# A change to a kernel

A Trainium2 kernel in raw Bass. Each change is traced through the code before it is run; then its result is given, and at the end why.

## The inputs

From the reference program:

~~~python
kernel_name = 'mk_flamingo_gated_d2_seqx_r8_daa9d4'
~~~

The reference program's inputs, by name, type and shape:

~~~text
x: float32 [16, 64, 256]
ctx_2048: float32 [16, 64, 256]
g_xattn: float32 [2]
g_ffn: float32 [2]
L0_xattn_ln_w: float32 [256]
L0_xattn_ln_b: float32 [256]
L0_xattn_wq: float32 [2048, 256]
L0_xattn_wq_scale: float32 []
L0_xattn_q_in_scale: float32 [256]
L0_xattn_wqx: float32 [2048, 256]
L0_xattn_wqx_scale: float32 []
L0_xattn_qx_in_scale: float32 [256]
L0_xattn_wk: float32 [1024, 256]
L0_xattn_wk_scale: float32 []
L0_xattn_k_in_scale: float32 [256]
L0_xattn_wv: float32 [1024, 256]
L0_xattn_wv_scale: float32 []
L0_xattn_v_in_scale: float32 [256]
L0_xattn_w_kv_x: float32 [2048, 256]
L0_xattn_qln_w: float32 [128]
L0_xattn_qln_b: float32 [128]
L0_xattn_kln_w: float32 [128]
L0_xattn_kln_b: float32 [128]
L0_xattn_qxln_w: float32 [128]
L0_xattn_qxln_b: float32 [128]
L0_xattn_kxln_w: float32 [128]
L0_xattn_kxln_b: float32 [128]
L0_xattn_wproj: float32 [256, 4096]
L0_xattn_proj_w_scale: float32 []
L0_xattn_proj_in_scale: float32 []
L0_xattn_proj_smooth: float32 [4096]
L0_ffn_router_w: float32 [32, 256]
L0_ffn_w_gate: float32 [32, 256, 96]
L0_ffn_w_up: float32 [32, 256, 96]
L0_ffn_w_down: float32 [32, 96, 256]
L1_xattn_gamma: float32 []
L1_ffn_gate_W_packed: int32 [2048, 128]
L1_ffn_gate_scales: float32 [2048, 8]
L1_ffn_up_W_packed: int32 [2048, 128]
L1_ffn_up_scales: float32 [2048, 8]
L1_ffn_down_W_packed: int32 [256, 1024]
L1_ffn_down_scales: float32 [256, 64]
~~~

## The kernel

This version passes the check below. Parts that the changes do not touch are left out, as marked.

~~~python
from contextlib import ExitStack
import numpy as np
import concourse.bass as bass
from concourse import mybir
ALU = mybir.AluOpType
ACT = mybir.ActivationFunctionType
AX = mybir.AxisListType
F32 = mybir.dt.float32
F32R = mybir.dt.float32r
BF16 = mybir.dt.bfloat16
U16 = mybir.dt.uint16
FP8 = mybir.dt.float8e4
I32 = mybir.dt.int32
P = 128
BATCH, SEQ, HID = 16, 64, 256
TOKENS = BATCH * SEQ
TILES = TOKENS // P
# ... lines 18 to 20 left out
EPS = 1e-5
FP8_MAX = 448.0
V_LNW, V_LNB, V_IN, V_HLN, V_SMOOTH, V_SCALAR = 0, 2, 4, 12, 20, 52
S_WQ, S_WQX, S_WK, S_WV, S_PW, S_PI, S_GX0, S_GX1, S_GF0, S_GF1, S_GAMMA = range(V_SCALAR, V_SCALAR + 11)
N_VEC = V_SCALAR + 11
EXPERTS, EXPERT_ROWS = 32, 96
STEPS = 8
class Core:
    pass
def row_stats(nc, dve, x, stats, mv, stats_out, s0, ready=None):
    for f in range(2):
        for n in range(4 * f, 4 * f + 4):
            if ready is not None:
                dve.wait_ge(*ready(n))
            nc.vector.bn_stats(stats[:, n, :], x[:, n, :]).then_inc(stats_out, 1)
        for n in range(4 * f, 4 * f + 4):
            dve.wait_ge(stats_out, s0 + 4 * f + n + 1)
            nc.vector.bn_aggr(mv[:, n, :], stats[:, n, :]).then_inc(stats_out, 1)
def row_rstd(nc, pool, mv, rstd, half_neg, stats_in, s0, chain, c0):
    for f in range(2):
        cols = slice(4 * f, 4 * f + 4)
        pool.wait_ge(stats_in, s0 + 8 * f + 8)
        nc.gpsimd.tensor_scalar(rstd[:, cols], mv[:, cols, 1], 1.0, EPS, ALU.mult, ALU.add).then_inc(chain, 1)
        pool.wait_ge(chain, c0 + 2 * f + 1)
        nc.gpsimd.tensor_tensor(rstd[:, cols], rstd[:, cols], half_neg[:, cols], ALU.pow).then_inc(chain, 1)
def row_scale(nc, dve, x, h, mv, rstd, rstd_in, d0, done):
    for n in range(TILES):
        if n % 4 == 0:
            dve.wait_ge(rstd_in, d0 + 2 * (n // 4) + 2)
        nc.vector.tensor_scalar(h[:, n, :], x[:, n, :], mv[:, n, 0:1], rstd[:, n:n + 1],
                                ALU.subtract, ALU.mult).then_inc(done, 1)
def round_to_fp8(nc, chain, y, e, out):
    chain(nc.vector.tensor_scalar(y, y, -FP8_MAX, FP8_MAX, ALU.max, ALU.min))
    chain(nc.vector.tensor_scalar(e.bitcast(U16), y.bitcast(U16), 0x7F80, None, ALU.bitwise_and))
    chain(nc.vector.tensor_scalar(e, e, 2.0 ** -6, 24.0, ALU.max, ALU.mult))
    chain(nc.vector.tensor_tensor(y, y, e, ALU.add))
    chain(nc.vector.tensor_tensor(out, y, e, ALU.subtract))
def gated_attention(nc, k, a):
    x, ident, centre, vec, ps = k.x, k.ident, k.centre, k.vec, k.ps
    with ExitStack() as st:
        sb = lambda name, shape, dt: st.enter_context(nc.sbuf_tensor(name, shape, dt))
        sem = lambda name: st.enter_context(nc.semaphore(name))
        c_rows = sb("c_rows", [P, TILES, HID], F32)
        h_rows = sb("h_rows", [P, TILES, HID], F32)
        stats = sb("stats", [P, TILES, 6], F32)
        mv = sb("mv", [P, TILES, 2], F32)
        row_std = sb("row_std", [P, TILES], F32)
        r_in = sb("r_in", [P, 8], F32)
        lnT = sb("lnT", [P, 512], F32)
        scaled16 = sb("scaled16", [P, 2, 4, 512], BF16)
        power16 = sb("power16", [P, 4, 512], BF16)
        xq = sb("xq", [P, 4, CH, TOKENS], F32R)
        ctx_hi = sb("ctx_hi", [P, CH, TOKENS], F32R)
        ctx_lo = sb("ctx_lo", [P, CH, TOKENS], F32R)
        w_scale = sb("w_scale", [P, 4 * CH], F32)
        r_smooth = sb("r_smooth", [P, 2, HEADS], F32)
        NB = 8
        w_rows = sb("w_rows", [P, NB, HID], F32)
        wp_rows = sb("wp_rows", [P, CH, 2, HPG * HD], F32)
        wt_hi = sb("wt_hi", [P, 2, CH, NB * P], F32R)
        wt_lo = sb("wt_lo", [P, 2, CH, NB * P], F32R)
        wp_hi = sb("wp_hi", [P, 2 * HPG, HID], F32R)
        wp_lo = sb("wp_lo", [P, 2 * HPG, HID], F32R)
        qT = sb("qT", [P, 2, BATCH, HPG, SEQ], F32)
        kT = sb("kT", [P, 2, TOKENS], F32)
        v_rows = sb("v_rows", [P, TILES, 2 * HD], F32)
        qn = sb("qn", [P, 2, 6, HD], F32)
        square = sb("square", [P, 6, HD], BF16)
        sumsq = sb("sumsq", [P, 2, 6], F32)
        rstd = sb("rstd6", [P, 2, 6], F32)
        mx = sb("mx", [P, 2, 8], F32)
        total = sb("total", [P, 2, 8], F32)
        probs = sb("probs", [P, 2, 8, SEQ], F32)
        pT = sb("pT", [P, 4, 2, P], F32)
        y16, e16 = scaled16[:, 0, 0:HPG], power16[:, 0:HPG]
        catq = sb("catq", [P, 2, HPG, 512], F32R)
        acc = sb("acc", [P, TILES, HID], F32)
        names = ("x_in0", "x_in1", "c_in", "v_in", "ident_in", "centre_in", "stats_done", "row_std_done", "row_normed", "c_turned", "c_high",
                 "c_low", "params_ready", "rows_turned", "affine_done", "scaled", "x_round", "quantised",
                 "w_in", "wp_in", "wt_ready", "wt_hi_done", "wt_lo_done", "wp_ready", "wp_hi_done", "wp_lo_done",
# ... lines 101 to 107 stand in the diff
        ROW_BANKS = (0, 1, 6, 7)
        def later(n):
            return not isinstance(n, int) or n > 0
        def all_steps(eng, step):
            step(0, 0, 0, attend=False, output=False)
            step(0, 0, 1, output=False)
            with eng.Fori(1, GROUPS - 1, 2) as g:
                step(g, 1, 0)
                step(g, 1, 1)
                step(g + 1, 0, 0)
                step(g + 1, 0, 1)
            step(GROUPS - 1, 1, 0, more=False)
            step(GROUPS - 1, 1, 1, more=False)
        @block.sync
        def _(sp):
            def load_rows(g):
                if later(4 * g):
                    sp.wait_ge(s["wt_ready"], 4 * g)
                for j, name in enumerate(("wq", "wqx")):
                    src = a[name].rearrange("(g h d) i -> g d h i", h=HPG, d=HD)
                    sp.dma_start(w_rows[:, HPG * j:HPG * j + HPG, :], src[g]).then_inc(s["w_in"], 16)
                for j, (name, part) in enumerate((("wk", 0), ("w_kv_x", 0), ("w_kv_x", 1), ("wv", 0))):
                    src = a[name].rearrange("(r g d) i -> r g d i", g=GROUPS, d=HD)[part]
                    sp.dma_start(w_rows[:, 4 + j, :], src[g]).then_inc(s["w_in"], 16)
            def load_output_rows(g):
                if later(2 * g):
                    sp.wait_ge(s["wp_ready"], 2 * g)
                for att in range(2):
                    src = a["wproj"].rearrange("(c o) (t g f) -> t g o c f", o=P, t=2, g=GROUPS)[att]
                    sp.dma_start(wp_rows[:, :, att, :], src[g]).then_inc(s["wp_in"], 16)
            x_rows = a["x"].rearrange("b s d -> (b s) d").rearrange("(n p) d -> p n d", p=P)
            for f in range(2):
                sp.dma_start(x[:, 4 * f:4 * f + 4, :], x_rows[:, 4 * f:4 * f + 4, :]).then_inc(s[f"x_in{f}"], 16)
            sp.dma_start(ident[:], a["ident"]).then_inc(s["ident_in"], 16)
            sp.dma_start(c_rows[:], a["ctx"].rearrange("b s d -> (b s) d").rearrange("(n p) d -> p n d", p=P)).then_inc(s["c_in"], 16)
            load_rows(0)
            load_output_rows(0)
            load_rows(1)
            with sp.Fori(1, GROUPS - 1) as g:
                load_output_rows(g)
                load_rows(g + 1)
            load_output_rows(GROUPS - 1)
        @block.tensor
        def _(pe):
            mm = nc.tensor.matmul
            def turn_weights(g, j, bank):
                if j == 0:
                    pe.wait_ge(s["w_in"], 96 * g + 96)
                c, half = divmod(j, 2)
                for b in range(4):
                    blk = 4 * half + b
                    last = mm(ps[:, bank, b * P:b * P + P], w_rows[:, blk, c * P:c * P + P],
                              centre[:] if blk < 6 else ident[:], start=True, stop=True)
                last.then_inc(s["wt_ready"], 1)
            def turn_output_weights(g, att, bank):
                if att == 0:
                    pe.wait_ge(s["wp_in"], 32 * g + 32)
                for h in range(HPG):
                    for c in range(CH):
                        last = nc.tensor.transpose(ps[:, bank, (h * CH + c) * P:(h * CH + c) * P + P],
                                                   wp_rows[:, c, att, h * HD:h * HD + HD], ident[:])
                last.then_inc(s["wp_ready"], 1)
            def project(h, half, i, par):
                first, tokens = PROJ + 2 * (i % 2), slice((4 * half + i) * P, (4 * half + i) * P + P)
                if later(4 * h + i - 1):
                    pe.wait_ge(s["tq_copied"], 4 * h + i - 1)
                    pe.wait_ge(s["tk_copied"], 4 * h + i - 1)
                for bank, col, n, kind, wcol in ((0, 0, 256, 0, 0), (0, 256, 256, 1, 256), (1, 0, 128, 2, 512),
                                                 (1, 128, 256, None, 640), (1, 384, 128, 3, 896)):
                    if kind is None:
                        terms = [(ctx_hi, wt_hi[:, par]), (ctx_hi, wt_lo[:, par]), (ctx_lo, wt_hi[:, par])]
                    else:
                        terms = [(xq[:, kind], wt_hi[:, par]), (xq[:, kind], wt_lo[:, par])]
                    steps = [(c, l, w) for c in range(CH) for l, w in terms]
                    for j, (c, left, w) in enumerate(steps):
                        last = mm(ps[:, first + bank, col:col + n], left[:, c, tokens], w[:, c, wcol:wcol + n],
                                  start=(j == 0), stop=(j == len(steps) - 1))
                last.then_inc(s["proj_ready"], 1)
            def turn_tile(h, i):
                pe.wait_ge(s["normed"], 4 * h + i + 1)
# ... lines 188 to 210 left out
            def values(u, half, r):
                pe.wait_ge(s["pt_copied"], 4 * u + 2 * r + 2)
                if r == 0:
                    pe.wait_ge(s["v_copied"], 4 * u + 4)
                    if later(2 * u):
                        pe.wait_ge(s["out_added"], 2 * u)
# ... lines 217 to 225 left out
            def outputs(v, g):
                pe.wait_ge(s["catq_ready"], 2 * v + 2)
                pe.wait_ge(s["wp_lo_done"], 2 * g + 2)
                for j in range(2):
# ... lines 230 to 236 left out
                    last.then_inc(s["out_ready"], 1)
# ... lines 238 to 314 left out
            pe.wait_ge(s["setup"], 1)
# ... lines 316 to 359 left out
                t = 4 * half + i
                act.wait_ge(s["tk_ready"], 4 * h + i + 1)
                for r in range(2):
                    last = nc.scalar.activation(kT[:, r, t * P:t * P + P], ps[:, PROJ + 2 * (i % 2) + 1, r * P:r * P + P],
                                                ACT.Identity, bias=vec[:, V_HLN + 5 + 2 * r:V_HLN + 6 + 2 * r],
                                                scale=vec[:, V_HLN + 4 + 2 * r:V_HLN + 5 + 2 * r])
                last.then_inc(s["tk_copied"], 1)
            def exponent(u, r):
                act.wait_ge(s["shifted"], 2 * u + r + 1)
                nc.scalar.activation(probs[:, r], probs[:, r], ACT.Exp, scale=float(HD) ** -0.5).then_inc(s["exp_done"], 1)
            def probs_out(u, r):
                act.wait_ge(s["pt_ready"], 2 * u + r + 1)
                if not (isinstance(u, int) and u == 0 and r == 0):
                    act.wait_ge(s["pv_ready"], 4 * u + 2 * r)
                for b in range(2):
                    rows = slice(64 * b, 64 * b + 64)
                    nc.scalar.copy(pT[rows, :, b, :], ps[rows, PT_BANK, :].rearrange("p (q m) -> p q m", q=4)
                                   ).then_inc(s["pt_copied"], 1)
            def step(g, par, half, attend=True, output=True, more=True):
                h = 2 * g + half
                u = h - 1
                def piece(n, bank):
                    if half == 0 or n == 0:
                        if more:
                            weights_high(g + 1, 1 - par, 3 * half + n, bank)
                    else:
                        output_weights_high(g, n - 1, bank)
                squares(h, half, 0)
                if attend:
                    exponent(u, 0)
                squares(h, half, 1)
                keys(h, half, 0)
                if attend:
                    exponent(u, 1)
                piece(0, PT_BANK)
                keys(h, half, 1)
                if attend:
                    probs_out(u, 0)
                squares(h, half, 2)
                piece(1, PT_BANK)
                squares(h, half, 3)
                keys(h, half, 2)
                if attend:
                    probs_out(u, 1)
                piece(2, S_BANK)
                keys(h, half, 3)
            act.dma_start(vec[:], a["vec"]).then_inc(s["v_in"], 16)
            act.dma_start(centre[:], a["centre"]).then_inc(s["centre_in"], 16)
            act.wait_ge(s["v_in"], 16)
            nc.scalar.activation(k.gain[:, :], vec[:, S_GX0:S_GF1 + 1], ACT.Tanh)
            for j in range(2 * CH):
                half, c = divmod(j, CH)
                act.wait_ge(s["c_turned"], j + 1)
                nc.scalar.copy(ctx_hi[:, c, half * 512:half * 512 + 512], ps[:, j, :]).then_inc(s["c_high"], 1)
            act.wait_ge(s["params_ready"], 6)
            for j in range(4):
                weights_high(0, 0, j, 4 + j)
            for j in range(2 * CH):
                half, c = divmod(j, CH)
                act.wait_ge(s["rows_turned"], j + 1)
                if j > 0:
                    act.wait_ge(s["scaled"], 4 * j)
                nc.scalar.activation(lnT[:], ps[:, ROW_BANKS[j], :], ACT.Identity, bias=vec[:, V_LNB + c:V_LNB + c + 1],
                                     scale=vec[:, V_LNW + c:V_LNW + c + 1]).then_inc(s["affine_done"], 1)
                act.wait_ge(s["affine_done"], j + 1)
                if j >= 2:
                    act.wait_ge(s["quantised"], j - 1)
                for t in range(4):
                    nc.scalar.activation(scaled16[:, j % 2, t, :], lnT[:], ACT.Copy, scale=r_in[:, CH * t + c:CH * t + c + 1]
                                         ).then_inc(s["scaled"], 1)
            all_steps(act, step)
            u = 2 * GROUPS - 1
            exponent(u, 0)
            exponent(u, 1)
            probs_out(u, 0)
            probs_out(u, 1)
        @block.gpsimd
        def _(pool):
            nc.gpsimd.memset(k.eps[:], EPS)
            nc.gpsimd.memset(k.half_neg[:], -0.5).then_inc(s["row_std_done"], 1)
# ... lines 440 to 445 stand in the diff
                pool.wait_ge(s["sq_done"], n + 1)
                if later(n - 1):
                    pool.wait_ge(s["normed"], n - 1)
                nc.gpsimd.tensor_tensor(rstd[:, i % 2, :], sumsq[:, i % 2, :], k.eps[:, 0:6], ALU.add
                                        ).then_inc(s["rstd_step"], 1)
                pool.wait_ge(s["rstd_step"], n + 1)
                nc.gpsimd.tensor_tensor(rstd[:, i % 2, :], rstd[:, i % 2, :], k.half_neg[:, 0:6], ALU.pow
                                        ).then_inc(s["rstd_ready"], 1)
            def normalise_probs(u, r):
                pool.wait_ge(s["rtotal_done"], 2 * u + r + 1)
                nc.gpsimd.tensor_tensor(probs[:, r], probs[:, r], total[:, r, :].unsqueeze(2).broadcast_to([P, 8, SEQ]),
                                        ALU.mult).then_inc(s["probs_ready"], 1)
            def step(g, par, half, attend=True, output=True, more=True):
                h = 2 * g + half
                rstd_of(h, 0)
                if attend:
                    normalise_probs(h - 1, 0)
                rstd_of(h, 1)
                if attend:
                    normalise_probs(h - 1, 1)
                rstd_of(h, 2)
                rstd_of(h, 3)
            all_steps(pool, step)
            u = 2 * GROUPS - 1
            normalise_probs(u, 0)
            normalise_probs(u, 1)
        @block.vector
        def _(dve):
            def quantise_rows(j):
                half, c = divmod(j, CH)
                n = [0]
                def chain(ins):
                    n[0] += 1
                    if n[0] == 5:
                        ins.then_inc(s["quantised"], 1)
                    else:
                        ins.then_inc(s["x_round"], 1)
                        dve.wait_ge(s["x_round"], 4 * j + n[0])
                dve.wait_ge(s["scaled"], 4 * j + 4)
                if j > 0:
                    dve.wait_ge(s["quantised"], j)
                round_to_fp8(nc, chain, scaled16[:, j % 2], power16[:], xq[:, :, c, half * 512:half * 512 + 512])
            def weights_low(g, par, j, bank):
                c, half = divmod(j, 2)
                dve.wait_ge(s["wt_hi_done"], 4 * g + j + 1)
                for col, n, scale in SCALED[half]:
                    cols = slice(half * 512 + col, half * 512 + col + n)
                    dst, high, src = wt_lo[:, par, c, cols], wt_hi[:, par, c, cols].bitcast(F32), ps[:, bank, col:col + n]
                    if scale is None:
                        last = nc.vector.tensor_tensor(dst, src, high, ALU.subtract)
                    else:
                        last = nc.vector.scalar_tensor_tensor(dst, src, w_scale[:, scale + c:scale + c + 1], high,
                                                              ALU.mult, ALU.subtract)
                last.then_inc(s["wt_lo_done"], 1)
            def output_weights_low(g, j, bank):
                dve.wait_ge(s["wp_hi_done"], 2 * g + j + 1)
                nc.vector.tensor_tensor(wp_lo[:, HPG * j:HPG * j + HPG, :].rearrange("p h o -> p (h o)"), ps[:, bank, :],
                                        wp_hi[:, HPG * j:HPG * j + HPG, :].rearrange("p h o -> p (h o)").bitcast(F32),
                                        ALU.subtract).then_inc(s["wp_lo_done"], 1)
            def normalise(h, i):
                n = 4 * h + i
                dve.wait_ge(s["rstd_ready"], n + 1)
                if later(n - 1):
                    dve.wait_ge(s["tk_ready"], n - 1)
                bank = PROJ + 2 * (i % 2)
                nc.vector.tensor_tensor(qn[:, i % 2, 0:4, :], ps[:, bank, :].rearrange("p (h d) -> p h d", h=4),
                                        rstd[:, i % 2, 0:4].unsqueeze(2).broadcast_to([P, 4, HD]), ALU.mult)
                dve.wait_ge(s["v_copied"], n + 1)
                nc.vector.tensor_tensor(qn[:, i % 2, 4:6, :], ps[:, bank + 1, 0:256].rearrange("p (h d) -> p h d", h=2),
                                        rstd[:, i % 2, 4:6].unsqueeze(2).broadcast_to([P, 2, HD]), ALU.mult
                                        ).then_inc(s["normed"], 1)
            def queries(h, half, i):
                t = 4 * half + i
                dve.wait_ge(s["tq_ready"], 4 * h + i + 1)
                for r in range(2):
                    last = nc.vector.tensor_scalar(qT[:, r, 2 * t:2 * t + 2].rearrange("p b h s -> p h b s"),
                                                   ps[:, PROJ + 2 * (i % 2), 256 * r:256 * r + 256].rearrange("p (h b s) -> p h b s", h=HPG, b=2),
                                                   vec[:, V_HLN + 2 * r:V_HLN + 2 * r + 1],
                                                   vec[:, V_HLN + 2 * r + 1:V_HLN + 2 * r + 2], ALU.mult, ALU.add)
                last.then_inc(s["tq_copied"], 1)
            def shift(u, r):
                dve.wait_ge(s["scores_ready"], 2 * u + r + 1)
                scores = ps[:, S_BANK, :].rearrange("p (b t) -> p b t", b=8)
                nc.vector.tensor_reduce(mx[:, r, :], scores, AX.X, ALU.max).then_inc(s["max_done"], 1)
                dve.wait_ge(s["max_done"], 2 * u + r + 1)
                if not (isinstance(u, int) and u == 0):
                    dve.wait_ge(s["pt_ready"], 2 * u + r - 1)
                nc.vector.tensor_tensor(probs[:, r], scores, mx[:, r, :].unsqueeze(2).broadcast_to([P, 8, SEQ]),
                                        ALU.subtract).then_inc(s["shifted"], 1)
            def totals(u, r):
                dve.wait_ge(s["exp_done"], 2 * u + r + 1)
                nc.vector.tensor_reduce(total[:, r, :], probs[:, r], AX.X, ALU.add).then_inc(s["total_done"], 1)
                dve.wait_ge(s["total_done"], 2 * u + r + 1)
                nc.vector.reciprocal(total[:, r, :], total[:, r, :]).then_inc(s["rtotal_done"], 1)
            def take(u, g, r):
                if later(2 * u + r):
                    dve.wait_ge(s["catq_ready"], 2 * u + r)
                for j in range(2):
                    dve.wait_ge(s["pv_ready"], 4 * u + 2 * r + j + 1)
                    dst = y16[:, :, j * 256:j * 256 + 256].rearrange("p h (b s) -> p b h s", b=4)
                    src = ps[:, CAT_BANK + j, :].rearrange("p (b h s) -> p b h s", b=4, h=HPG)
                    for h in range(HPG):
                        factor = r_smooth[:, r, bass.ds(2 * g + h, 1)] if not isinstance(g, int) else r_smooth[:, r, 2 * g + h:2 * g + h + 1]
                        last = nc.vector.tensor_scalar(dst[:, :, h, :], src[:, :, h, :], factor, None, ALU.mult)
                    last.then_inc(s["cat_taken"], 1)
            def quantise(u, r):
                dve.wait_ge(s["cat_taken"], 4 * u + 2 * r + 2)
                if later(2 * u):
                    dve.wait_ge(s["out_ready"], 2 * u)
                steps = [0]
                def chain(ins):
                    steps[0] += 1
                    if steps[0] == 5:
                        ins.then_inc(s["catq_ready"], 1)
                    else:
                        ins.then_inc(s["round_step"], 1)
                        dve.wait_ge(s["round_step"], 4 * (2 * u + r) + steps[0])
                round_to_fp8(nc, chain, y16, e16, catq[:, r])
            def add_outputs(v, half):
                for j in range(2):
                    dve.wait_ge(s["out_ready"], 2 * v + j + 1)
                    rows = acc[:, 4 * half + 2 * j:4 * half + 2 * j + 2, :].rearrange("p t o -> p (t o)")
                    nc.vector.tensor_tensor(rows, rows, ps[:, CAT_BANK + j, :], ALU.add).then_inc(s["out_added"], 1)
            def step(g, par, half, attend=True, output=True, more=True):
                h = 2 * g + half
                u, ug = h - 1, (g if half else g - 1)
                def piece(n, bank):
                    if half == 0 or n == 0:
                        if more:
                            weights_low(g + 1, 1 - par, 3 * half + n, bank)
                    else:
                        output_weights_low(g, n - 1, bank)
                if attend:
                    shift(u, 0)
                normalise(h, 0)
                if attend:
                    totals(u, 0)
                queries(h, half, 0)
                if output:
                    quantise(u - 1, 1)
                if attend:
                    shift(u, 1)
                normalise(h, 1)
                if attend:
                    totals(u, 1)
                piece(0, PT_BANK)
                if output:
                    add_outputs(u - 1, half)
                queries(h, half, 1)
                if attend:
# ... lines 596 to 607 stand in the diff
                if attend:
                    take(u, ug, 1)
                queries(h, half, 3)
            row_stats(nc, dve, x, stats, mv, s["stats_done"], 0, ready=lambda n: (s[f"x_in{n // 4}"], 16))
            dve.wait_ge(s["v_in"], 16)
            nc.vector.reciprocal(r_in[:], vec[:, V_IN:V_IN + 8]).then_inc(s["params_ready"], 1)
            nc.vector.reciprocal(r_smooth[:], vec[:, V_SMOOTH:V_SMOOTH + 2 * HEADS].rearrange("p (a h) -> p a h", a=2)
                                 ).then_inc(s["params_ready"], 1)
            for t in range(4):
                nc.vector.tensor_scalar(w_scale[:, CH * t:CH * t + CH], vec[:, V_IN + CH * t:V_IN + CH * t + CH],
# ... lines 618 to 624 stand in the diff
                dve.wait_ge(s["c_high"], j + 1)
                nc.vector.tensor_tensor(ctx_lo[:, c, cols], ps[:, j, :], ctx_hi[:, c, cols].bitcast(F32), ALU.subtract
                                        ).then_inc(s["c_low"], 1)
            row_scale(nc, dve, h_rows, h_rows, mv, row_std, s["row_std_done"], 5, s["row_normed"])
            dve.wait_ge(s["params_ready"], 6)
            for j in range(4):
# ... lines 631 to 636 stand in the diff
            totals(u, 0)
            quantise(u - 1, 1)
            shift(u, 1)
            totals(u, 1)
            add_outputs(u - 1, 0)
            take(u, GROUPS - 1, 0)
            quantise(u, 0)
            take(u, GROUPS - 1, 1)
            quantise(u, 1)
# ... lines 646 to 652 stand in the diff
def turn_normalised(nc, k, name, interleaved):
    x, ident, ps = k.x, k.ident, k.ps
    with ExitStack() as st:
        sb = lambda n, shape, dt: st.enter_context(nc.sbuf_tensor(name + n, shape, dt))
        sem = lambda n: st.enter_context(nc.semaphore(name + n))
        h = sb("h", [P, TILES, HID], F32)
        stats = sb("stats", [P, TILES, 6], F32)
        mv = sb("mv", [P, TILES, 2], F32)
        rstd = sb("rstd", [P, TILES], F32)
        stats_done, rstd_step, normed, turned, high = [sem(n) for n in ("stats_done", "rstd_step", "normed", "turned", "high")]
        block = st.enter_context(nc.Block())
        @block.gpsimd
        def _(pool):
            row_rstd(nc, pool, mv, rstd, k.half_neg, stats_done, 0, rstd_step, 0)
        @block.vector
        def _(dve):
            row_stats(nc, dve, x, stats, mv, stats_done, 0)
            row_scale(nc, dve, x, h, mv, rstd, rstd_step, 0, normed)
            for j in range(2 * CH):
                c, half = divmod(j, 2)
                cols = slice(half * 512, half * 512 + 512)
                dve.wait_ge(high, j + 1)
                nc.vector.tensor_tensor(k.hT_lo[:, c, cols], ps[:, j, :], k.hT_hi[:, c, cols].bitcast(F32), ALU.subtract)
        @block.tensor
        def _(pe):
            pe.wait_ge(normed, TILES)
            for j in range(2 * CH):
                c, half = divmod(j, 2)
                for t in range(4):
                    rows = h[:, half * 4 + t, :]
                    src = rows.rearrange("p (j c) -> p c j", c=CH)[:, c, :] if interleaved else rows[:, c * P:c * P + P]
                    last = nc.tensor.transpose(ps[:, j, t * P:t * P + P], src, ident[:])
                last.then_inc(turned, 1)
        @block.scalar
        def _(act):
            for j in range(2 * CH):
                c, half = divmod(j, 2)
                act.wait_ge(turned, j + 1)
                nc.scalar.copy(k.hT_hi[:, c, half * 512:half * 512 + 512], ps[:, j, :]).then_inc(high, 1)
def route(nc, k, a):
    E, K = EXPERTS, 8
    ps, ident = k.ps, k.ident
    with ExitStack() as st:
        sb = lambda n, shape, dt: st.enter_context(nc.sbuf_tensor("route_" + n, shape, dt))
        sem = lambda n: st.enter_context(nc.semaphore("route_" + n))
        r_rows = sb("r_rows", [P, CH, E], F32)
        r_hi = sb("r_hi", [P, CH, E], F32R)
        r_lo = sb("r_lo", [P, CH, E], F32R)
        ident16 = sb("ident16", [P, P], BF16)
        probs = sb("probs", [P, TILES, E], F32)
        rest = sb("rest", [P, TILES, E], F32)
        parts = sb("parts", [P, TILES, 3, E], BF16)
        col = sb("col", [P, TILES], F32)
        top = sb("top", [P, TILES, K], F32)
        r_in, split, logits_ready, shifted, exp_done, step, parts_ready, turned, copied = [
            sem(n) for n in ("r_in", "split", "logits_ready", "shifted", "exp_done", "step", "parts_ready", "turned", "copied")]
        block = st.enter_context(nc.Block())
        logits = ps[:, 0, 0:TILES * E].rearrange("p (n e) -> p n e", e=E)
        over = lambda v: v.unsqueeze(2).broadcast_to([P, TILES, E])
        @block.sync
        def _(sp):
            sp.dma_start(r_rows[:], a["router"]).then_inc(r_in, 16)
        @block.tensor
        def _(pe):
            pe.wait_ge(split, 2)
            for n in range(TILES):
                steps = [(c, l, w) for c in range(CH) for l, w in ((k.hT_hi, r_hi), (k.hT_hi, r_lo), (k.hT_lo, r_hi))]
                for j, (c, left, w) in enumerate(steps):
                    last = nc.tensor.matmul(ps[:, 0, n * E:n * E + E], left[:, c, n * P:n * P + P], w[:, c, :],
                                            start=(j == 0), stop=(j == len(steps) - 1))
            last.then_inc(logits_ready, 1)
            pe.wait_ge(parts_ready, 2)
            for n in range(TILES):
                last = nc.tensor.transpose(ps[0:3 * E, 1, :].bitcast(BF16)[:, n * P:n * P + P],
                                           parts[:, n].rearrange("p c e -> p (c e)"), ident16[:])
            last.then_inc(turned, 1)
        @block.scalar
        def _(act):
            act.wait_ge(shifted, 1)
            nc.scalar.activation(probs[:], probs[:], ACT.Exp).then_inc(exp_done, 1)
# ... lines 733 to 1357 left out
~~~

## The check

Each version is built for the chip and then run in the instruction-level simulator with its race detector on. The run must end, and the outputs must be finite and agree with the reference within bounds. A version can fail by a data race, a semaphore race, a deadlock, NaN or inf, wrong values, a read of memory that it has not written, or a refusal by the build. The simulator fills memory that was never written with NaN and refuses most reads of bytes that still belong to an earlier tile.

## Change 1, to the kernel above

~~~diff
--- before.py
+++ after.py
@@ -101,7 +101,7 @@
                  "proj_ready", "sq_done", "rstd_step", "rstd_ready", "normed", "v_copied", "tq_ready", "tk_ready",
                  "tq_copied", "tk_copied", "scores_ready", "max_done", "shifted", "exp_done", "total_done",
                  "rtotal_done", "probs_ready", "pt_ready", "pt_copied", "pv_ready", "cat_taken", "round_step", "catq_ready",
-                 "out_ready", "out_added", "setup", "fin_step")
+                 "out_ready", "out_added", "setup", "acc_zeroed", "fin_step")
         s = {n: sem("g_" + n) for n in names}
         block = st.enter_context(nc.Block())
         PROJ, S_BANK, PT_BANK, CAT_BANK = 0, 4, 5, 6
@@ -440,6 +440,7 @@
             pool.wait_ge(s["row_std_done"], 1)
             row_rstd(nc, pool, mv, row_std, k.half_neg, s["stats_done"], 0, s["row_std_done"], 1)
             row_rstd(nc, pool, mv, row_std, k.half_neg, s["stats_done"], 2 * TILES, s["row_std_done"], 5)
+            nc.gpsimd.memset(acc[:], 0.0).then_inc(s["acc_zeroed"], 1)
             nc.gpsimd.memset(pT[:], 0.0).then_inc(s["setup"], 1)
             def rstd_of(h, i):
                 n = 4 * h + i
@@ -596,12 +597,10 @@
                     take(u, ug, 0)
                 piece(1, PT_BANK)
                 if not attend:
-                    quantise_rows(2)
+                    quantise_rows(3)
                 normalise(h, 2)
                 if attend:
                     quantise(u, 0)
-                else:
-                    quantise_rows(3)
                 queries(h, half, 2)
                 normalise(h, 3)
                 piece(2, S_BANK)
@@ -618,7 +617,6 @@
                                         vec[:, S_WQ + t:S_WQ + t + 1], None, ALU.mult).then_inc(s["params_ready"], 1)
             row_scale(nc, dve, x, h_rows, mv, row_std, s["row_std_done"], 1, s["row_normed"])
             row_stats(nc, dve, h_rows, stats, mv, s["stats_done"], 2 * TILES, ready=lambda n: (s["row_normed"], n + 1))
-            nc.vector.memset(acc[:], 0.0).then_inc(s["fin_step"], 1)
             for j in range(2 * CH):
                 half, c = divmod(j, CH)
                 cols = slice(half * 512, half * 512 + 512)
@@ -631,6 +629,8 @@
                 weights_low(0, 0, j, 4 + j)
             quantise_rows(0)
             quantise_rows(1)
+            quantise_rows(2)
+            dve.wait_ge(s["acc_zeroed"], 1)
             all_steps(dve, step)
             u = 2 * GROUPS - 1
             shift(u, 0)
@@ -646,7 +646,7 @@
             add_outputs(u, 1)
             nc.vector.tensor_scalar(mx[:, 0, 0:1], vec[:, S_PW:S_PW + 1], vec[:, S_PI:S_PI + 1], k.gain[:, 0:1],
                                     ALU.mult, ALU.mult).then_inc(s["fin_step"], 1)
-            dve.wait_ge(s["fin_step"], 2)
+            dve.wait_ge(s["fin_step"], 1)
             dve.wait_ge(s["out_added"], 4 * GROUPS)
             nc.vector.scalar_tensor_tensor(x[:].rearrange("p t o -> p (t o)"), acc[:].rearrange("p t o -> p (t o)"),
                                            mx[:, 0, 0:1], x[:].rearrange("p t o -> p (t o)"), ALU.mult, ALU.add)
~~~

### Trace

1. The diff, in order.
 - The name list gains semaphore `acc_zeroed`.
 - Pool gains `memset(acc[:], 0.0)` incrementing it, between the second `row_rstd` and the `pT` memset (`setup`).
 - In the first DVE step, `quantise_rows(2)` leaves and `quantise_rows(3)` moves ahead of `normalise(h, 2)`. These touch `scaled16`, `power16`, `xq`, `x_round`, `quantised`.
 - DVE loses its `acc` memset with its `fin_step` increment.
 - DVE gains `quantise_rows(2)` and `wait_ge(acc_zeroed, 1)` before `all_steps`.
 - The final `fin_step` wait falls from 2 to 1.

2. New Pool operand. `acc` is SBUF F32, [128, 8, 256], or 8192 bytes per partition. A memset there is legal on GpSimd, whose prohibition concerns PSUM. The allocation is unchanged, so no space is added.

3. Who uses `acc` afterwards? `add_outputs` reads and writes `rows` on DVE, and the last `scalar_tensor_tensor` reads all of it. Every `add_outputs` is inside `all_steps` or after it. The wait on `acc_zeroed` stands just before `all_steps`. The increment is attached to the memset, and the Trainium skill's GPSIMD page says completion means all eight cores' writes have landed. The first `add_outputs`, in `step(1, 1, 0)`, is therefore ordered.

4. Can the wait on `acc_zeroed` hang? Pool reaches the memset after `row_rstd` at s0=0 and s0=16. Its waits are `stats_done` 8, 16, 24 and 32. DVE makes 16 increments per `row_stats` call, and both calls precede the new wait. The chain waits are 2, 4, 6 and 8: `row_std_done` starts with 1 from `half_neg`, then takes four increments per call and ends at 9. `row_scale` needs 3, 5, then 7, 9, all given before the new memset. No cycle is formed.

5. Does delaying `setup` hurt? PE waits for `setup` 1, and the Pool instruction supplying it now waits on nothing new. It still covers the `pT` memset. Its former neighbours leave no dependence on `acc`.

6. `fin_step`: formerly memset gave 1 and the final `tensor_scalar` gave 2. Now that `tensor_scalar` gives 1 and the wait asks for 1. With the old increment gone, no other printed increment can satisfy it, so `mx[:, 0, 0:1]` is complete before use. Left-out lines could hold another use; the printed ones show none.

7. Does removing the DVE memset expose a pair? Its neighbours are the last `bn_aggr` and the first `ctx_lo` subtraction. The latter waits `c_high` 1 and touches neither `stats` nor `mv`. The later consumer of `mv`, `row_scale`, waits for `row_std_done`, fed after `stats_done`. Nothing depended on the memset as a spacer.

8. Can early `quantise_rows(2)` deadlock? It waits `scaled` 12, then `quantised` 2. ACT at j=2 waits `scaled` 8 and `quantised` 1; at j=3, `scaled` 12 and `quantised` 2. Calls 0 and 1 already gave `quantised` 2. Thus ACT can supply 12 and 16.
 Could PE hold `rows_turned` 3 until something from DVE's first step? Its code is left out, but DVE's first action there is `normalise(0, 0)`, waiting `rstd_ready` 1, which needs Pool's `sq_done` 1, with squares issued by ACT only in `all_steps`, after all four row passes. Such a PE dependence would already have deadlocked the passing order. The wait precedes nothing PE could have needed.

9. `quantise_rows(3)` waits `scaled` 16 and `quantised` 3. ACT finishes `scaled` 16 before its first step, so placement before `normalise(0, 2)` blocks nothing. `x_round` waits remain 1–4, 5–8, 9–12, 13–16, since calls still run 0, 1, 2, 3. `quantised` reaches 3 and 4 no later in DVE order than before, so no hidden PE wait on those counts loses its supplier.

10. Buffer overlap: call 2 reads `scaled16[:, 0]`, last filled by ACT j=2. ACT j=3 writes `scaled16[:, 1]` after `quantised` 2. Call 3 rewrites `power16` after `quantised` 3. Call 2 writes `xq` tokens 512–1023, whereas half 0 projections read tokens 0–511. The first `take` overwrites `y16` in slot 0, well after call 2's fifth operation, whose completion call 3 waited upon.

11. Middle and last trips: `attend` is true, so neither quantiser recurs; loop formulas in g are untouched. The last `out_added` wait is unchanged.

12. The riskiest new access is Pool's `acc` memset against DVE's first accumulation. The line `dve.wait_ge(s["acc_zeroed"], 1)` closes it. Counts agree and reordered calls keep their suppliers; the forecast is a pass.

Verdict before the run: it passes the check (chance of passing: 95 in 100).

### Result

The version passed the check.

## Why change 1 passed

A near version deadlocked:

~~~text
DeadlockException: Deadlock detected!
simulate(): machine quiescent with 20 timeline(s) still parked — deadlock:
  core 0 I-156: parked on SemWait { wait: SyncWait { sync_type: semaphore, id: 108, ant_name: Some("g_row_normed"), wait_mode: sem_ge_imm, wait_value: Some(12), wait_reg: None }, receive_overhead_ns: 12 }
  core 0 I-2108: parked on SemWait { wait: SyncWait { sync_type: semaphore, id: 113, ant_name: Some("g_rows_turned"), wait_mode: sem_ge_imm, wait_value: Some(1), wait_reg: None }, receive_overhead_ns: 8 }
[cut]
~~~

From that version to this one:

~~~diff
--- before.py
+++ after.py
@@ -617,5 +617,4 @@
                                         vec[:, S_WQ + t:S_WQ + t + 1], None, ALU.mult).then_inc(s["params_ready"], 1)
             row_scale(nc, dve, x, h_rows, mv, row_std, s["row_std_done"], 1, s["row_normed"])
-            dve.wait_ge(s["acc_zeroed"], 1)
             row_stats(nc, dve, h_rows, stats, mv, s["stats_done"], 2 * TILES, ready=lambda n: (s["row_normed"], n + 1))
             for j in range(2 * CH):
@@ -632,4 +631,5 @@
             quantise_rows(1)
             quantise_rows(2)
+            dve.wait_ge(s["acc_zeroed"], 1)
             all_steps(dve, step)
             u = 2 * GROUPS - 1
~~~

The easiest place to break is the position of `dve.wait_ge(s["acc_zeroed"], 1)`. On Pool, `nc.gpsimd.memset(acc[:], 0.0)` stands behind the second `row_rstd`, which waits for `stats_done` 24 and 32. DVE's first `row_stats` ends at 16, and only the second one supplies 17 to 32. In this version that call comes before the wait, so Pool reaches the memset. The wait still precedes every `add_outputs`, the first in `step(1, 1, 0)`, so the zeroing is ordered before any accumulation.

The near version puts the wait before the second `row_stats`. DVE then waits for Pool's memset while Pool waits for `stats_done` 24: a cycle. The message fits. The first `row_scale` gives `row_normed` 8 and the second, now unreachable, would give 9 to 16, so a wait for 12 stays parked. `rows_turned` 1 is ACT's wait in its row loop, likely downstream through PE. The two parked waits of the cycle itself are not in the printed part of the message. The rule comes from the code: a wait must not stand ahead of the increments that its own supplier needs.

The added `quantise_rows(2)` needs `scaled` 12 and `quantised` 2. ACT needs no more than `quantised` 2 to give `scaled` 16. The final `fin_step` wait of 1 matches the one printed increment left.

On a chip. No chip run of this version is shown, and a pass in the simulator leaves that open.

The trace in hindsight. The forecast was right. Step 4 decided it: recounted, the Pool waits are 8, 16, 24, 32, each `row_stats` gives 16, `row_std_done` ends at 9, and both DVE calls precede the new wait. That is the order which the near version broke. Step 8 inferred the left-out PE row turns from the old order, and relied on `squares`, also left out; step 6 left unseen uses of `fin_step` open. The pass settles both for the simulator.

To carry over. When an initialisation moves to another engine's queue, list the waits ahead of it there and check that the consumer's new wait stands after the increments that meet them and before the first use.
